# A change to a kernel

A Trainium2 kernel in raw Bass for eight cores. Each change is traced through the code before it is run; then its result is given, and at the end why.

## The inputs

From the reference program:

~~~python
kernel_name = 'mk_adaln_d1_jaxref_1024_f83685'
def setup_inputs(seed: int = 0):
    np.random.seed(seed)
    _w = jnp.asarray
    def _L0_attn_setup():
        import jax, jax.numpy as jnp
        import numpy as np
        B, S, D_IN = (4, 2048, 1024)
        D_Q = D_K = D_V = 1024
        key = jax.random.key(seed)
        ks = jax.random.split(key, 6)
        s = lambda d: 1.0 / np.sqrt(d)
        return {'x': jax.random.normal(ks[0], (B, S, D_IN), dtype=jnp.float32), 'Wk': jax.random.normal(ks[1], (D_K, D_IN), dtype=jnp.float32) * s(D_IN), 'Wq': jax.random.normal(ks[2], (D_Q, D_IN), dtype=jnp.float32) * s(D_IN), 'Wv': jax.random.normal(ks[3], (D_V, D_IN), dtype=jnp.float32) * s(D_IN), 'Wa': jax.random.normal(ks[4], (D_Q, D_K), dtype=jnp.float32) * s(D_K), 'Wb': jax.random.normal(ks[5], (D_V, D_V), dtype=jnp.float32) * s(D_V)}
    _L0_attn_in = _L0_attn_setup()
    def _L0_ffn_setup():
        import jax, jax.numpy as jnp
        import numpy as np
        BITS = 8
        LORA_RANK = 16
        LORA_ALPHA = 32
        SCALING = LORA_ALPHA / LORA_RANK
        def fake_quant_weight(w, bits=BITS):
            qmax = 2.0 ** (bits - 1) - 1
            scale = jnp.max(jnp.abs(w)) / qmax
            wq = jnp.clip(jnp.round(w / scale), -qmax - 1, qmax) * scale
            return w + jax.lax.stop_gradient(wq - w)
        def qat_lora_linear(x, W, b, A, B):
            Wq = fake_quant_weight(W)
            base = jnp.einsum('bsi,oi->bso', x, Wq) + b
            lora = jnp.einsum('bsr,or->bso', jnp.einsum('bsi,ri->bsr', x, A), B)
            return base + SCALING * lora
        key = jax.random.key(seed)
        ks = jax.random.split(key, 9)
        d, f = (1024, 4096)
        s_in = 1.0 / np.sqrt(d)
        s_ff = 1.0 / np.sqrt(f)
        return {'hidden_states': jax.random.normal(ks[0], (4, 2048, d), jnp.float32), 'W_fc': jax.random.normal(ks[1], (f, d), jnp.float32) * s_in, 'b_fc': jnp.zeros((f,), jnp.float32), 'A_fc': jax.random.normal(ks[2], (LORA_RANK, d), jnp.float32) * s_in, 'B_fc': jnp.zeros((f, LORA_RANK), jnp.float32), 'W_proj': jax.random.normal(ks[3], (d, f), jnp.float32) * s_ff, 'b_proj': jnp.zeros((d,), jnp.float32), 'A_proj': jax.random.normal(ks[4], (LORA_RANK, f), jnp.float32) * s_ff, 'B_proj': jnp.zeros((d, LORA_RANK), jnp.float32)}
    _L0_ffn_in = _L0_ffn_setup()
    _L0_c = _w((lambda *s: np.random.randn(*s).astype(np.float32) * 0.05)(4, 1024))
    _L0_wmod = _w((lambda *s: np.random.randn(*s).astype(np.float32) * 0.05)(1024, 6 * 1024) * (1024 ** -0.5))
    _d = {
        "L0_attn_x": _L0_attn_in["x"],
        "L0_attn_Wk": _L0_attn_in["Wk"],
        "L0_attn_Wq": _L0_attn_in["Wq"],
        "L0_attn_Wv": _L0_attn_in["Wv"],
        "L0_attn_Wa": _L0_attn_in["Wa"],
        "L0_attn_Wb": _L0_attn_in["Wb"],
        "L0_ffn_W_fc": _L0_ffn_in["W_fc"],
        "L0_ffn_b_fc": _L0_ffn_in["b_fc"],
        "L0_ffn_A_fc": _L0_ffn_in["A_fc"],
        "L0_ffn_B_fc": _L0_ffn_in["B_fc"],
        "L0_ffn_W_proj": _L0_ffn_in["W_proj"],
        "L0_ffn_b_proj": _L0_ffn_in["b_proj"],
        "L0_ffn_A_proj": _L0_ffn_in["A_proj"],
        "L0_ffn_B_proj": _L0_ffn_in["B_proj"],
        "L0_c": _L0_c,
        "L0_wmod": _L0_wmod,
    }
    _x0 = _d["L0_attn_x"]
    _d["L0_attn_x"] = jax.random.normal(jax.random.fold_in(jax.random.key(seed), 1), (4, 4096, 1024), dtype=_x0.dtype)
    del _x0
    return _d
~~~

## The kernel

This version passes the check below. Parts that the changes do not touch are left out, as marked.

~~~python
import numpy as np
import ml_dtypes
import concourse.bass as bass
import concourse.mybir as mybir
from concourse.bass_utils import run_bass_kernel_spmd
from concourse.alu_op_type import AluOpType as OP
from contextlib import ExitStack
F32 = mybir.dt.float32
BF16 = mybir.dt.bfloat16
AF = mybir.ActivationFunctionType
AX = mybir.AxisListType
S, OWN, D, FF, R = 4096, 2048, 1024, 4096, 16
# ... lines 13 to 21 left out
QUANT_A = [0] * 10 + [2, 2, 2, 2, 2, 2]
QUANT_B = [0] * 9 + [6, 8, 8, 8, 8, 8, 6]
I_FIN = 9
NQO = 6
# ... lines 26 to 55 stand in the diff
    _stage("wv", _c, "wv", _c + 1, len(LOADS) % 4)
N_START = len(LOADS)
RING = (0, 1, 2, 3, 8, 9)
_n = {"wm": 24, "am": 0, "qz": 0}
def _fill(kind, count):
    for _ in range(count):
        k = _n[kind]
        sem = {"wm": "mac", "am": "amx", "qz": "qz2"}[kind]
        _stage(kind, k, sem, k + 1, RING[(len(LOADS) - N_START) % 6])
        _n[kind] = k + 1
N_IT = []
for _i in range(NQT):
    _fill("am", AMAX_A[_i])
    _fill("qz", QUANT_A[_i])
    if _i == I_FIN:
        for _k in range(4):
            _stage("lo", _k, "lora", _k + 1, RING[(len(LOADS) - N_START) % 6])
    if _i >= 2:
        _fill("wm", MACS[_i])
    _fill("am", AMAX_B[_i])
    _fill("qz", QUANT_B[_i])
    N_IT.append(len(LOADS))
PLACE = {what: n for n, what in enumerate(LOADS)}
BEFORE, USES = [], []
for _m in range(len(LOADS)):
    _same = [j for j in range(_m) if SLOT[j] == SLOT[_m]]
# ... lines 82 to 92 stand in the diff
    "gmx", "amx", "amr", "amst", "amg", "fin", "lora", "qz1", "qz2",
    "qf0", "qf1", "qf2", "qf3", "qf4", "qf5", "qp0", "qp1", "qp2", "qp3", "qp4", "qp5",
    "std2", "rs2", "wf0", "wf1", "wf2", "wf3", "wf4", "wf5", "wf6", "wf7",
    "wp0", "wp1", "wp2", "wp3", "gbl", "gbs", "fx0", "fx1", "fxn", "ftr", "fh2",
# ... lines 97 to 99 left out
def build():
# ... lines 101 to 129 left out
    KF = sb("KF", 32768, BF16)
    VT = sb("VT", 32768, BF16)
    R2 = sb("R2", 8192, BF16)
    R1 = sb("R1", 8192, BF16)
    R3 = sb("R3", 8192, BF16)
    ST = sb("ST", 4096)
    XR = sb("XR", 1024)
    MA = sb("MA", 2048)
    BC = sb("BC", 2304)
    QS = sb("QS", 2048, BF16)
    idb = sb("idb", 128, BF16)
    ones = sb("ones", 128)
    epsc = sb("epsc", 1)
# ... lines 143 to 155 left out
    lcol = sb("lcol", 16)
# ... lines 157 to 160 left out
    inv2 = sb("inv2", 2)
    qsc = sb("qsc", 2)
    def stg(n):
        t = SLOT[n]
# ... lines 165 to 176 stand in the diff
    amb = BC[:, 0:256]
    ah = BC[:, 1024:1536].bitcast(BF16)
    ahT = BC[:, 1536:2048].bitcast(BF16)
    qout = [MA[:, 0:512].bitcast(BF16), MA[:, 512:1024].bitcast(BF16)] + [
        R3[:, 4096 + j * 1024:4096 + (j + 1) * 1024] for j in range(4)]
    afc = BC[:, 0:512].bitcast(BF16)
    bfcB = BC[:, 512:1024].bitcast(BF16)
    apj = BC[:, 2048:2304].bitcast(BF16)
    bpjB = MA[:, 1024:1536].bitcast(BF16)
    l1 = MA[:, 1536:1792].bitcast(BF16)
    l2 = MA[:, 1792:2048].bitcast(BF16)
    hid_tiles = [R2, R1]
    gbs_bc, gbb_bc = ST[:, 2048:3072], ST[:, 3072:4096]
    res = [MA[:, 0:1024], XR[:]]
# ... lines 191 to 201 stand in the diff
        o = half * 16384 + ic * 2048 + t0
        return KF[:, o:o + n]
    def kf_tile(kt):
        half, t0 = kt // 16, (kt % 16) * 128
# ... lines 206 to 208 left out
    def bank(b):
        return PS[:, b * 512:(b + 1) * 512]
# ... lines 211 to 214 left out
    BO, BTA, BTB = 4, 6, 7
    COL_BANK = {0: 4, 1: 5, 3: 7, 4: 7}
    sm = {n: es.enter_context(nc.semaphore("s_" + n)) for n in SEMS}
    def st_wait(e, n):
        e.wait_ge(sm["st%d" % SLOT[n]], 16 * USES[n])
# ... lines 220 to 233 left out
    def src_of(kind, k):
        if kind == "wm":
# ... lines 236 to 244 left out
        w = {"wa": wa_in, "wq": wq_in, "wk": wk_in, "wb": wbT_in}[kind]
# ... lines 246 to 254 left out
    with nc.Block() as blk:
        @blk.sync
        def _(e):
            e.dma_start(out=ccol[:], in_=ccol_in).then_inc(sm["ld0"], 16)
            e.dma_start(out=idb[:], in_=idb_in).then_inc(sm["ld0"], 16)
            e.dma_start(out=bfc[:], in_=bfc_in).then_inc(sm["ld0"], 16)
# ... lines 261 to 283 stand in the diff
                while n < N_IT[i]:
                    load(n)
                    n += 1
            all_stored(e, range(32))
# ... lines 288 to 319 left out
            vt3 = VT[:].rearrange("p (h o) -> p h o", h=32)
# ... lines 321 to 339 left out
        def _(e):
            e.memset(ones[:], 1.0)
            e.memset(epsc[:], 1e-5).then_inc(sm["kset"], 1)
            def cast(kind, c, dst):
                n = PLACE[(kind, c)]
# ... lines 345 to 347 left out
            for c in range(8):
                cast("wq", c, wq_sb)
            for c in range(8):
                cast("wk", c, wk_sb)
# ... lines 352 to 359 stand in the diff
                e.wait_ge(sm["qz2"], k + 1)
                e.dma_start(out=w_dst(k), in_=qout[k % NQO]).then_inc(sm[qstore_sem(k)], 16)
            qk = 0
            for i in range(NQT + 2):
                t = i - 2
                if i == 5:
# ... lines 366 to 372 stand in the diff
                                ).then_inc(sm["xr"], 16)
                if i == I_FIN:
                    e.wait_ge(sm["amr"], 2)
                    e.dma_start(out=am_hbm, in_=amr[:]).then_inc(sm["amst"], 16)
# ... lines 377 to 380 left out
                if t >= 0:
                    e.wait_ge(sm["x1v"], 2 * (t + 1))
                    e.dma_start(out=x1_hbm[t * 128:(t + 1) * 128, :], in_=XR[:]
# ... lines 384 to 405 left out
        def _(e):
            def mac(k):
                n = PLACE[("wm", k)]
                seg, kc = k // 8, k % 8
                st_wait(e, n)
                if kc == 0:
                    if seg >= 2:
                        e.wait_ge(sm["mpe"], seg - 1)
                    if k == 0:
                        e.wait_ge(sm["silu"], 1)
                    e.tensor_scalar(out=acc[seg % 2], in0=stg(n), scalar1=scol[:, 0:1],
                                    scalar2=None, op0=OP.mult).then_inc(sm["mac"], 1)
                else:
                    e.wait_ge(sm["mac"], k)
                    e.scalar_tensor_tensor(out=acc[seg % 2], in0=stg(n),
                                           scalar=scol[:, kc:kc + 1], in1=acc[seg % 2],
                                           op0=OP.mult, op1=OP.add).then_inc(sm["mac"], 1)
            def col_evict(seg):
                e.wait_ge(sm["mpe"], seg + 1)
                e.tensor_scalar(out=cols[SEG[seg]][:], in0=bank(COL_BANK[seg])[:, 0:8],
                                scalar1=1.0 if SEG[seg] in ("ca", "cb") else 0.0,
                                scalar2=None, op0=OP.add).then_inc(sm["mev"], 1)
            def gate_evict(seg, nself):
                e.wait_ge(sm["mpe"], seg + 1)
                e.tensor_copy(out=ga_bc, in_=pO).then_inc(sm["gmx"], 1)
                e.wait_ge(sm["gmx"], 3 * nself - 2)
                e.scalar_tensor_tensor(out=acc[seg % 2], in0=ga_bc, scalar=-1.0, in1=ga_bc,
                                       op0=OP.mult, op1=OP.max).then_inc(sm["gmx"], 1)
                e.tensor_scalar(out=ga_bc, in0=ga_bc, scalar1=0.0, scalar2=2.0, op0=OP.is_ge,
                                op1=OP.mult)
                e.wait_ge(sm["gmx"], 3 * nself - 1)
                e.tensor_scalar(out=acc[seg % 2], in0=acc[seg % 2], scalar1=0.25, scalar2=None, op0=OP.max
                                ).then_inc(sm["gmx"], 1)
                e.wait_ge(sm["gmx"], 3 * nself)
                e.scalar_tensor_tensor(out=ga_bc, in0=ga_bc, scalar=-1.0, in1=acc[seg % 2],
                                       op0=OP.add, op1=OP.mult).then_inc(sm["mev"], 1)
            def ln_stats(k):
                n = PLACE[("x", k)]
# ... lines 444 to 450 left out
            def ln_apply(k):
                n = PLACE[("x", k)]
                e.wait_ge(sm["lstd"], k + 1)
                e.reciprocal(out=rstd1[:, k:k + 1], in_=std1[:, k:k + 1]).then_inc(sm["rstd"], 1)
                e.wait_ge(sm["rstd"], k + 1)
                if k % 2 == 1:
                    e.scalar_tensor_tensor(out=nmr1[:, k:k + 1], in0=mv[:, 2 * k:2 * k + 1],
# ... lines 458 to 463 stand in the diff
                                    scalar1=mv[:, 2 * k:2 * k + 1], scalar2=rstd1[:, k:k + 1],
                                    op0=OP.subtract, op1=OP.mult).then_inc(sm["xn"], 1)
            def own_block(b):
                e.wait_ge(sm["kfe"], 4 * (b + 1))
                if b == 0:
                    e.wait_ge(sm["mev"], 2)
                if b >= 2:
                    e.wait_ge(sm["qmm"], 8 * (b - 1))
                for ic in range(8):
                    i_ = e.tensor_scalar(out=R3[:, (b % 2) * 4096 + ic * 512:
                                                (b % 2) * 4096 + (ic + 1) * 512],
                                         in0=kf(0, ic, b * 512, 512),
                                         scalar1=cols["ca"][:, ic:ic + 1],
                                         scalar2=cols["sa"][:, ic:ic + 1],
                                         op0=OP.mult, op1=OP.add)
                i_.then_inc(sm["hown"], 1)
            for k in range(4):
                ln_stats(k)
                if k >= 1:
                    ln_apply(k - 1)
            for j in range(16):
                mac(j)
                if j % 4 == 3:
                    k = 4 + j // 4
                    ln_stats(k)
                    ln_apply(k - 1)
                if j == 13:
                    col_evict(0)
            ln_apply(7)
            col_evict(1)
            own_block(0)
            for k in range(8, 32):
# ... lines 496 to 503 stand in the diff
                st_wait(e, n)
                e.tensor_reduce(out=amt[:, k:k + 1], in_=stg(n), axis=AX.X, op=OP.max,
                                apply_absolute_value=True).then_inc(sm["amx"], 1)
            def quant1(k):
                n = PLACE[("qz", k)]
# ... lines 509 to 511 left out
            def scales():
                e.wait_ge(sm["amx"], 64)
                for m in range(2):
                    e.tensor_reduce(out=amr[:, m:m + 1], in_=amt[:, m * 32:(m + 1) * 32],
                                    axis=AX.X, op=OP.max).then_inc(sm["amr"], 1)
# ... lines 517 to 530 left out
            def lora_ops():
                e.memset(l1, 0.0)
                e.memset(l2, 0.0)
                for k, (dst, w, sc) in enumerate(((afc, 1024, None), (bfcB, 1024, inv2[:, 0:1]),
                                                  (apj, 512, None), (bpjB, 1024, inv2[:, 1:2]))):
                    n = PLACE[("lo", k)]
                    st_wait(e, n)
                    if sc is None:
                        e.tensor_copy(out=dst, in_=stg(n)[:, 0:w]).then_inc(sm["lora"], 1)
# ... lines 540 to 546 stand in the diff
                                         in0=bankT(BTB)[:, ic * 128:(ic + 1) * 128],
                                         scalar1=cols["ca"][:, ic:ic + 1],
# ... lines 549 to 554 stand in the diff
                    e.tensor_tensor(out=XR[:, vc * 512:(vc + 1) * 512], in0=bank(BO + vc),
                                    in1=XR[:, vc * 512:(vc + 1) * 512], op=OP.add
                                    ).then_inc(sm["x1v"], 1)
                e.wait_ge(sm["x1v"], 2 * t + 2)
                e.bn_stats(out=bst[:, 0:6], in_=XR[:, 0:512])
                e.bn_stats(out=bst[:, 6:12], in_=XR[:, 512:1024]).then_inc(sm["bns"], 1)
                e.wait_ge(sm["bns"], 33 + t)
                e.bn_aggr(out=mv2[:, 2 * t:2 * t + 2], in_=bst[:, 0:12]).then_inc(sm["ln2"], 1)
            def sums(t):
                c, m = (t % 2) * 8, (t % 2) * 8
                e.wait_ge(sm["expB"], t + 1)
                e.scalar_tensor_tensor(out=lcol[:, c + 2:c + 3], in0=lcol[:, c:c + 1],
                                       scalar=mcol[:, m + 4:m + 5], in1=lcol[:, c + 1:c + 2],
                                       op0=OP.mult, op1=OP.add).then_inc(sm["linv"], 1)
                e.wait_ge(sm["linv"], 2 * t + 1)
                e.reciprocal(out=lcol[:, c + 3:c + 4], in_=lcol[:, c + 2:c + 3]
# ... lines 571 to 573 left out
                e.tensor_copy(out=alphaT[:, g * 1024:(g + 1) * 1024], in_=bankT(BTA)
                              ).then_inc(sm["tAe"], 1)
            mk, ak, qk = 16, 0, 0
            for i in range(NQT):
# ... lines 578 to 597 stand in the diff
                if i == 1:
                    gate_evict(2, 1)
                if i == I_FIN:
                    scales2()
                    lora_ops()
                for _j in range(MACS[i]):
                    mac(mk)
# ... lines 605 to 623 left out
                if i == 1:
                    for g in range(16):
                        e.wait_ge(sm["vmm"], (g // 2) * 2 + 2)
                        if g == 0:
                            e.wait_ge(sm["mev"], 3)
                        o = g * 512
                        e.tensor_tensor(out=wvb[:, o:o + 512],
                                        in0=bank((6, 7, 4, 5)[g % 4]),
                                        in1=ga_bc[:, (g % 2) * 512:(g % 2 + 1) * 512], op=OP.mult
# ... lines 633 to 640 stand in the diff
                    e.wait_ge(sm["ftr"], kt - 1)
                e.tensor_scalar(out=QS[:, (kt % 2) * 1024:(kt % 2 + 1) * 1024],
                                in0=ST[:, (kt % 2) * 1024:(kt % 2 + 1) * 1024],
                                scalar1=mv2[:, 2 * kt:2 * kt + 1], scalar2=rstd2[:, kt:kt + 1],
                                op0=OP.subtract, op1=OP.mult).then_inc(sm["fxn"], 1)
            def ff_evict(kt):
# ... lines 647 to 650 left out
                for ic in range(8):
                    o = ic * 512 + tt * 128
                    i_ = e.tensor_scalar(out=h2(tb)[:, o:o + 128],
# ... lines 654 to 657 left out
                i_.then_inc(sm["fh2"], 1)
            def ff_l1(tb):
                e.wait_ge(sm["l1mm"], tb + 1)
                e.tensor_copy(out=l1, in_=bank(BTA)).then_inc(sm["l1e"], 1)
# ... lines 662 to 666 left out
            ff_norm(0)
            for kt in range(4):
                if kt + 1 < 4:
# ... lines 670 to 676 stand in the diff
            e.tensor_scalar(out=gbs_bc, in0=gbs_bc, scalar1=qsc[:, 1:2], scalar2=None,
                            op0=OP.mult).then_inc(sm["gbs"], 1)
            e.wait_ge(sm["std2"], 2)
# ... lines 680 to 682 left out
            for tb in range(4):
# ... lines 684 to 686 left out
                for j in range(4):
                    e.tensor_copy(out=l2[32 * j:32 * j + 16, :],
                                  in_=bank(0)[32 * j:32 * j + 16, :]).then_inc(sm["l2e"], 1)
                for tt in range(4):
# ... lines 691 to 693 left out
                    for vc in range(2):
# ... lines 695 to 697 left out
                        e.tensor_tensor(out=tmp, in0=bank(BO + vc),
# ... lines 699 to 710 left out
        def _(e):
            e.wait_ge(sm["ld0"], 48)
            e.activation(out=scol[:], in_=ccol[:], func=AF.Silu).then_inc(sm["silu"], 1)
            def cast(kind, c, dst):
                n = PLACE[(kind, c)]
                st_wait(e, n)
                e.activation(out=dst[:, c * 1024:(c + 1) * 1024], in_=stg(n), func=AF.Copy
                             ).then_inc(sm[kind], 1)
            def std_dev(k):
                e.wait_ge(sm["lnv"], k + 1)
                e.activation(out=std1[:, k:k + 1], in_=mv[:, 2 * k + 1:2 * k + 2], func=AF.Sqrt,
                             bias=epsc[:, 0:1]).then_inc(sm["lstd"], 1)
            def keys(k):
                e.wait_ge(sm["xtr"], k + 1)
                if k == 16:
                    e.wait_ge(sm["mmm"], 16)
                e.activation(out=kf_tile(k),
                             in_=bankT(BTA + k % 2).rearrange("p (i t) -> p i t", i=8),
                             func=AF.Copy).then_inc(sm["kfe"], 1)
            def ln_apply(k):
                n = PLACE[("x", k)]
                st_wait(e, n)
                e.wait_ge(sm["nmean"], k // 2 + 1)
                if k == 17:
                    e.wait_ge(sm["t2mm"], 16)
                e.activation(out=VT[:, k * 1024:(k + 1) * 1024], in_=stg(n), func=AF.Identity,
                             scale=rstd1[:, k:k + 1], bias=nmr1[:, k:k + 1]
                             ).then_inc(sm["xnp"], 1)
# ... lines 739 to 754 stand in the diff
                             ).then_inc(sm["t2a"], 1)
            def fold2(g):
                e.wait_ge(sm["mmm"], g + 1)
                e.activation(out=m_sb[:, g * 512:(g + 1) * 512], in_=bank(g % 6), func=AF.Copy
                             ).then_inc(sm["ma"], 1)
            for c in range(8):
                cast("wa", c, wa_sb)
            for g in range(16):
                fold1(g)
            e.wait_ge(sm["kset"], 1)
            std_dev(0)
            std_dev(1)
            for g in range(16):
                fold2(g)
                if g in (1, 3):
                    std_dev(2 + g // 2)
                    ln_apply(g)
                if g >= 8 and g % 2 == 0:
                    keys((g - 8) // 2)
                if g == 10 or g == 14:
                    std_dev(4 + (g - 10) // 4)
            ln_apply(5)
            keys(4)
            std_dev(6)
            keys(5)
            std_dev(7)
            ln_apply(7)
            keys(6)
            keys(7)
            std_dev(8)
# ... lines 785 to 802 stand in the diff
                e.activation(out=alphaT[:, o:o + 1024], in_=bankT(BTA), func=AF.Copy
                             ).then_inc(sm["tBe"], 1)
            def quant2(k):
# ... lines 806 to 808 left out
                if k == 0:
                    e.wait_ge(sm["mev"], 6)
                e.activation(out=qout[k % NQO], in_=stg(PLACE[("qz", k)]), func=AF.Copy,
                             bias=-MAGIC).then_inc(sm["qz2"], 1)
            def heads(i):
# ... lines 814 to 818 left out
                e.activation(out=ah, in_=pO, func=AF.Copy, scale=lcol[:, c + 3:c + 4]
                             ).then_inc(sm["ahv"], 1)
            qk = 0
            for i in range(NQT):
# ... lines 823 to 829 left out
                e.wait_ge(sm["mA"], i + 1)
                if i >= 1:
                    e.wait_ge(sm["trA"], 2 * i)
# ... lines 833 to 851 stand in the diff
            e.activation(out=std2[:, 0:14], in_=mv2[:, 1:28:2], func=AF.Sqrt,
                         bias=epsc[:, 0:1]).then_inc(sm["std2"], 1)
            evict_b(15, 0)
            evict_b(15, 1)
            heads(15)
            for tb in range(4):
                for oc in range(32):
                    e.wait_ge(sm["fc"], tb * 32 + oc + 1)
                    if tb == 0 and oc == 0:
                        e.wait_ge(sm["pv"], 16)
                    if tb == 0 and oc == 16:
                        e.wait_ge(sm["op"], 32)
                    if tb > 0 and oc == 0:
                        e.wait_ge(sm["pj"], 8 * tb)
                    e.activation(out=hid(oc), in_=bank(oc % 8), func=AF.Gelu,
                                 bias=bfc[:, oc:oc + 1], scale=qsc[:, 0:1]
                                 ).then_inc(sm["gelu"], 1)
                if tb == 0:
                    e.wait_ge(sm["ln2"], 16)
                    e.activation(out=std2[:, 14:16], in_=mv2[:, 29:32:2], func=AF.Sqrt,
                                 bias=epsc[:, 0:1]).then_inc(sm["std2"], 1)
        @blk.tensor
        def _(e):
            def mm(out, lhsT, rhs, k, n):
                return e.matmul(out=out, lhsT=lhsT, rhs=rhs, start=(k == 0), stop=(k == n - 1))
            def t2(g, c):
                kc, h = g // 2, g % 2
                return mm(bank(g % 8), wa_sb[:, c * 1024 + kc * 128:c * 1024 + (kc + 1) * 128],
                          wq_sb[:, c * 1024 + h * 512:c * 1024 + (h + 1) * 512], c, 8)
            for c in range(8):
                e.wait_ge(sm["wa"], c + 1)
                e.wait_ge(sm["wq"], c + 1)
                for g in range(8):
                    i_ = t2(g, c)
                    if c == 7:
                        i_.then_inc(sm["t2mm"], 1)
            for g in range(8, 16):
                e.wait_ge(sm["t2a"], g - 7)
                for c in range(8):
                    i_ = t2(g, c)
                i_.then_inc(sm["t2mm"], 1)
            def tokens(k):
                e.wait_ge(sm["xnp" if k % 2 else "xn"], k // 2 + 1)
                if k == 0:
                    e.wait_ge(sm["ld0"], 48)
                if k >= 2:
                    e.wait_ge(sm["kfe"], k - 1)
                for ic in range(8):
                    i_ = e.transpose(out=bankT(BTA + k % 2)[:, ic * 128:(ic + 1) * 128],
                                     in_=VT[:, k * 1024 + ic * 128:k * 1024 + (ic + 1) * 128],
                                     identity=idb[:])
                i_.then_inc(sm["xtr"], 1)
            e.wait_ge(sm["wk"], 8)
            e.wait_ge(sm["t2a"], 16)
            for g in range(16):
# ... lines 907 to 909 left out
                for kc in range(8):
                    i_ = mm(bank(g % 6),
                            t2_sb[:, kc * 1024 + ic * 128:kc * 1024 + (ic + 1) * 128],
                            wk_sb[:, kc * 1024 + h * 512:kc * 1024 + (h + 1) * 512], kc, 8)
                i_.then_inc(sm["mmm"], 1)
                if g >= 7 and g % 2 == 1 and g < 15:
                    tokens((g - 7) // 2)
            def mod_cols(seg):
                e.wait_ge(sm["mac"], 8 * (seg + 1))
                for ic in range(8):
                    i_ = e.matmul(out=bank(COL_BANK[seg])[:, ic:ic + 1],
                                  lhsT=acc[seg % 2][:, ic * 128:(ic + 1) * 128],
                                  rhs=ones[:, 0:1], start=True, stop=True)
                i_.then_inc(sm["mpe"], 1)
            def mod_gate(seg):
                e.wait_ge(sm["mac"], 8 * (seg + 1))
                for h in range(2):
                    i_ = e.matmul(out=bank(BO + h), lhsT=ones[:],
                                  rhs=acc[seg % 2][:, h * 512:(h + 1) * 512],
                                  start=True, stop=True)
                i_.then_inc(sm["mpe"], 1)
            def vfold(ic):
                for h in range(2):
                    b_ = (6, 7, 4, 5)[(2 * ic + h) % 4]
                    for c in range(8):
                        i_ = mm(bank(b_),
                                wv_sb[:, ic * 1024 + c * 128:ic * 1024 + (c + 1) * 128],
                                wb_sb[:, c * 1024 + h * 512:c * 1024 + (h + 1) * 512], c, 8)
                    i_.then_inc(sm["vmm"], 1)
            def query_mm(n):
# ... lines 940 to 949 stand in the diff
            e.wait_ge(sm["ma"], 12)
            e.wait_ge(sm["kset"], 1)
            for k in range(4, 7):
                if k == 5:
                    mod_cols(0)
                tokens(k)
            tokens(7)
# ... lines 957 to 968 stand in the diff
                    for jb in range(4):
                        i_ = mm(bank(jb), QS[:, p * 1024 + oc * 128:p * 1024 + (oc + 1) * 128],
                                kf(half, oc, jb * 512, 512), oc, 8)
                if part == 3:
                    i_.then_inc(sm["sB" if half else "sA"], 1)
            def flip(alpha, g, sem):
                for j in range(8):
                    jb = g * 8 + j
                    i_ = e.transpose(out=bankT(BTA)[:, j * 128:(j + 1) * 128],
                                     in_=alpha[:, jb * 128:(jb + 1) * 128], identity=idb[:])
                i_.then_inc(sm[sem], 1)
            def values(i, j0, j1):
                for jc in range(j0, j1):
                    for vc in range(2):
                        i_ = mm(bank(BO + vc), alphaT[:, jc * 128:(jc + 1) * 128],
                                VT[:, jc * 1024 + vc * 512:jc * 1024 + (vc + 1) * 512], jc, 32)
                if j1 == 32:
                    i_.then_inc(sm["pv"], 1)
            def heads_t(t):
                e.wait_ge(sm["ahv"], t + 1)
                for ic in range(8):
                    i_ = e.transpose(out=bankT(BTB)[:, ic * 128:(ic + 1) * 128],
                                     in_=ah[:, ic * 128:(ic + 1) * 128], identity=idb[:])
                i_.then_inc(sm["aht"], 1)
            def out_proj(t):
                e.wait_ge(sm["ahe"], t + 1)
                for vc in range(2):
                    for ic in range(8):
# ... lines 997 to 1036 stand in the diff
                    if i >= 2:
                        e.wait_ge(sm["x1v"], 2 * (i - 1))
                    values(i - 1, 0, 16)
                e.wait_ge(sm["expA"], i + 1)
                if i == 0:
# ... lines 1042 to 1047 stand in the diff
                if i == 1:
                    values(0, 28, 32)
                    e.wait_ge(sm["wb"], 8)
                    for ic in range(8):
# ... lines 1052 to 1064 left out
            def ff_tokens(kt):
# ... lines 1066 to 1068 left out
                for ic in range(8):
                    i_ = e.transpose(out=bankT(BTA + kt % 2)[:, ic * 128:(ic + 1) * 128],
                                     in_=QS[:, (kt % 2) * 1024 + ic * 128:
                                            (kt % 2) * 1024 + (ic + 1) * 128], identity=idb[:])
                i_.then_inc(sm["ftr"], 1)
            def ff_l1(tb):
# ... lines 1075 to 1077 left out
                for ic in range(8):
                    i_ = mm(bank(BTA), afc[:, ic * 128:(ic + 1) * 128],
                            h2(tb)[:, ic * 512:(ic + 1) * 512], ic, 8)
                i_.then_inc(sm["l1mm"], 1)
            def ff_group(tb, G):
# ... lines 1083 to 1086 left out
                elif tb > 0 and G == 0:
                    e.wait_ge(sm["gelu"], n0)
                    e.wait_ge(sm["l2e"], 4 * tb)
                elif tb > 0:
# ... lines 1091 to 1093 left out
                for j in range(4):
                    e.matmul(out=bank((G * 4 + j) % 8),
                             lhsT=bfcB[32 * j:32 * (j + 1), G * 128:(G + 1) * 128],
                             rhs=l1[32 * j:32 * (j + 1), :], start=True, stop=False)
                for j in range(4):
                    oc = G * 4 + j
                    for ic in range(8):
                        o = ic * 4096 + oc * 128
                        i_ = e.matmul(out=bank(oc % 8), lhsT=KF[:, o:o + 128],
                                      rhs=h2(tb)[:, ic * 512:(ic + 1) * 512],
                                      start=False, stop=(ic == 7))
                    i_.then_inc(sm["fc"], 1)
            e.wait_ge(sm["tAe"], 32)
            e.wait_ge(sm["expB"], 16)
            flip(alphaB, 0, "trB")
            heads_t(14)
# ... lines 1110 to 1120 left out
            heads_t(15)
# ... lines 1122 to 1125 left out
            for tb in range(4):
                for hc in range(32):
                    e.wait_ge(sm["gelu"], tb * 32 + max(hc + 1, 25))
                    j = hc % 4
                    i_ = e.matmul(out=bank(0)[32 * j:32 * j + 16, :],
                                  lhsT=apj[:, hc * 16:(hc + 1) * 16], rhs=hid(hc),
                                  start=(hc < 4), stop=(hc >= 28))
                    if hc >= 28:
                        i_.then_inc(sm["l2mm"], 1)
                for tt in range(4):
                    kt = tb * 4 + tt
                    for vc in range(2):
                        if kt > 0:
                            e.wait_ge(sm["pjm"], 2 * (kt - 1) + vc + 1)
                        for hc in range(32):
# ... lines 1141 to 1143 left out
                            e.matmul(out=bank(BO + vc), lhsT=hid(hc)[:, tt * 128:(tt + 1) * 128],
                                     rhs=VT[:, o:o + 512], start=(hc == 0), stop=False)
                        if tt == 0 and vc == 0:
                            e.wait_ge(sm["l2e"], 4 * (tb + 1))
                        e.matmul(out=bank(BO + vc), lhsT=l2[:, tt * 128:(tt + 1) * 128],
# ... lines 1149 to 1162 left out
def kernel(L0_attn_x, L0_attn_Wk, L0_attn_Wq, L0_attn_Wv, L0_attn_Wa, L0_attn_Wb,
# ... lines 1164 to 1172 left out
    for j in range(4):
        for ic in range(8):
            lora[0, :, ic * 128 + 32 * j:ic * 128 + 32 * j + R] = \
                a_fc[:, ic * 128:(ic + 1) * 128].T
        for g in range(8):
            oc = 4 * g + j
            lora[1, 32 * j:32 * j + R, g * 128:(g + 1) * 128] = \
                b_fcB[oc * 128:(oc + 1) * 128, :].T
# ... lines 1181 to 1215 left out
~~~

## The check

Each version is built for the chip and then run in the instruction-level simulator with its race detector on. The run must end, and the outputs must be finite and agree with the reference within bounds. A version can fail by a data race, a semaphore race, a deadlock, NaN or inf, wrong values, a read of memory that it has not written, or a refusal by the build. The simulator fills memory that was never written with NaN and refuses most reads of bytes that still belong to an earlier tile.

## Change 1, to the kernel above

~~~diff
--- before.py
+++ after.py
@@ -26,30 +26,32 @@
 LOADS = []
 FREED = []
 SLOT = []
+RING0 = (0, 1, 2, 3, 10, 11, 12, 13, 4, 5, 6, 7)
+RING1 = (4, 5, 6, 7, 0, 1, 2, 3)
 def _stage(kind, k, sem, count, slot):
     LOADS.append((kind, k))
     FREED.append((sem, count))
     SLOT.append(slot)
-def _wm(k, ring):
-    _stage("wm", k, "mac", k + 1, len(LOADS) % ring)
-def _x(k):
-    _stage("x", k, "xnp" if k % 2 else "xn", k // 2 + 1, len(LOADS) % 8)
+def _wm(k, slot):
+    _stage("wm", k, "mac", k + 1, slot)
+def _x(k, slot):
+    _stage("x", k, "xnp" if k % 2 else "xn", k // 2 + 1, slot)
 for _c in range(8):
-    _stage("wa", _c, "wa", _c + 1, len(LOADS) % 8)
-    _stage("wq", _c, "wq", _c + 1, len(LOADS) % 8)
+    _stage("wa", _c, "wa", _c + 1, RING0[len(LOADS) % 12])
+    _stage("wq", _c, "wq", _c + 1, RING0[len(LOADS) % 12])
 for _c in range(8):
-    _stage("wk", _c, "wk", _c + 1, len(LOADS) % 8)
+    _stage("wk", _c, "wk", _c + 1, RING0[len(LOADS) % 12])
 for _k in range(4):
-    _x(_k)
+    _x(_k, RING0[len(LOADS) % 12])
 for _k in range(16):
-    _wm(_k, 8)
+    _wm(_k, RING0[len(LOADS) % 12])
     if _k % 4 == 3:
-        _x(4 + _k // 4)
+        _x(4 + _k // 4, RING0[len(LOADS) % 12])
 for _k in range(8, 32):
-    _x(_k)
+    _x(_k, RING1[len(LOADS) % 8])
 N_X = len(LOADS)
 for _k in range(8):
-    _wm(16 + _k, 4)
+    _wm(16 + _k, len(LOADS) % 4)
 for _c in range(8):
     _stage("wb", _c, "wb", _c + 1, len(LOADS) % 4)
 for _c in range(8):
@@ -82,11 +84,11 @@
     BEFORE.append(_same[-1] if _same else None)
     USES.append(len(_same) + 1)
 SEMS = (
-    "ld0", "kset", "silu", "st0", "st1", "st2", "st3", "st4", "st5", "st6", "st7", "st8", "st9",
+    "ld0", "kset", "silu", "st0", "st1", "st2", "st3", "st4", "st5", "st6", "st7", "st8", "st9", "st10", "st11", "st12", "st13",
     "wa", "wq", "wk", "wv", "wb", "mac", "mpe", "mev", "gbst",
     "t2mm", "t2a", "mmm", "ma", "vmm", "vev",
     "bns", "lnv", "lstd", "rstd", "nmean", "xn", "xnp", "xtr", "kfe", "hown", "qmm", "qev",
-    "qs0", "qs1", "qs2", "qs3", "qs4", "qs5", "qs6", "qs7", "ql0", "ql1",
+    "qb0", "qb1", "qb2", "qb3", "ql0", "ql1",
     "sA", "sB", "mA", "nm", "expA", "expB", "corr", "resc", "linv",
     "trA", "trB", "tAe", "tBe", "pv", "ahv", "aht", "ahe", "op", "x1v", "ln2",
     "xr", "x1s0", "x1s1", "x1s2", "x1s3",
@@ -165,12 +167,14 @@
         if t < 4:
             return ST[:, t * 1024:(t + 1) * 1024]
         if t < 8:
-            return R1[:, (t - 4) * 2048:(t - 3) * 2048].bitcast(F32)
-        return R3[:, (t - 8) * 2048:(t - 7) * 2048].bitcast(F32)
+            return R2[:, (t - 4) * 2048:(t - 3) * 2048].bitcast(F32)
+        if t < 10:
+            return R3[:, (t - 8) * 2048:(t - 7) * 2048].bitcast(F32)
+        return VT[:, 8192 + (t - 10) * 2048:8192 + (t - 9) * 2048].bitcast(F32)
     wa_sb, wq_sb = VT[:, 16384:24576], VT[:, 24576:32768]
     wk_sb, t2_sb = KF[:, 16384:24576], KF[:, 24576:32768]
     wb_sb, wv_sb = R3[:], R1[:]
-    m_sb, wvb = R2[:], R1[:]
+    m_sb, wvb = R1[:], R1[:]
     alphaA, alphaB, alphaT = R2[:, 0:2048], R2[:, 2048:4096], R2[:, 4096:8192]
     acc = [MA[:, 0:1024], MA[:, 1024:2048]]
     ga_bc = BC[:, 0:1024]
@@ -191,11 +195,17 @@
     tmp = BC[:, 1024:1536]
     def hid(oc):
         return hid_tiles[oc // 16][:, (oc % 16) * 512:(oc % 16 + 1) * 512]
+    def q_bank(n):
+        return n % 4 if n < 24 else 4 + n % 2
+    def tokens_after(n):
+        if n < 8:
+            return 8 + n // 2 if n % 2 == 1 else None
+        return n + 4 if n < 24 else None
     def qring(n):
         t = n % 8
         if t < 4:
-            return QS[:, t * 512:(t + 1) * 512]
-        return BC[:, 1024 + (t - 4) * 256:1024 + (t - 3) * 256].bitcast(BF16)
+            return BC[:, 1024 + t * 256:1024 + (t + 1) * 256].bitcast(BF16)
+        return XR[:, (t - 4) * 256:(t - 3) * 256].bitcast(BF16)
     def h2(tb):
         return R3[:, (tb % 2) * 4096:(tb % 2 + 1) * 4096]
     def kf(half, ic, t0, n):
@@ -261,23 +271,25 @@
             def load(n):
                 if BEFORE[n] is not None:
                     e.wait_ge(sm[FREED[BEFORE[n]][0]], FREED[BEFORE[n]][1])
-                if SLOT[n] >= 8 and BEFORE[n] is None:
+                if SLOT[n] in (8, 9) and BEFORE[n] is None:
                     e.wait_ge(sm["vmm"], 16)
                 e.dma_start(out=stg(n), in_=src_of(*LOADS[n])
                             ).then_inc(sm["st%d" % SLOT[n]], 16)
-            for n in range(N_X + 4):
+            n_q = PLACE[("x", 20)]
+            for n in range(n_q):
                 load(n)
-            for s in range(8):
-                e.wait_ge(sm["qs%d" % s], 16 * 4)
+            e.wait_ge(sm["qb0"], 16 * 8)
             for i in range(2):
                 e.dma_start(out=QS[:, i * 1024:(i + 1) * 1024], in_=q_hbm[i]
                             ).then_inc(sm["ql%d" % i], 16)
-            for n in range(N_X + 4, N_START):
+            for n in range(n_q, N_START):
                 load(n)
             n = N_START
             for i in range(NQT):
                 if i >= 1 and i + 1 < NQT:
                     e.wait_ge(sm["sB"], i)
+                    if (i + 1) % 4 == 0:
+                        e.wait_ge(sm["qb%d" % ((i + 1) // 4)], 16 * 8)
                     p = (i + 1) % 2
                     e.dma_start(out=QS[:, p * 1024:(p + 1) * 1024], in_=q_hbm[i + 1]
                                 ).then_inc(sm["ql%d" % p], 16)
@@ -352,8 +364,6 @@
             e.wait_ge(sm["qmm"], 32)
             for c in range(8):
                 cast("wb", c, wb_sb)
-            e.wait_ge(sm["xn"], 16)
-            e.wait_ge(sm["xnp"], 16)
             for c in range(8):
                 cast("wv", c, wv_sb)
             def quant_store(k):
@@ -366,7 +376,10 @@
                     e.wait_ge(sm["mev"], 6)
                     e.dma_start(out=gb_hbm, in_=ga_bc[0:1, :]).then_inc(sm["gbst"], 16)
                 if t >= 0:
-                    if t >= 1:
+                    if t == 0:
+                        for b in range(4):
+                            e.wait_ge(sm["qb%d" % b], 16 * 8)
+                    else:
                         e.wait_ge(sm["x1s%d" % ((t - 1) // 4)], 16 * ((t - 1) % 4 + 1))
                         e.wait_ge(sm["ln2"], t)
                     e.dma_start(out=XR[:], in_=x_in[t * 128:(t + 1) * 128, :]
@@ -458,6 +471,8 @@
                                            scalar=-1.0, in1=rstd1[:, k:k + 1], op0=OP.mult,
                                            op1=OP.mult).then_inc(sm["nmean"], 1)
                 else:
+                    if k == 8:
+                        e.wait_ge(sm["xnp"], 4)
                     if k == 16:
                         e.wait_ge(sm["t2mm"], 16)
                     e.tensor_scalar(out=VT[:, k * 1024:(k + 1) * 1024], in0=stg(n),
@@ -496,8 +511,8 @@
                 ln_stats(k)
                 if k > 8:
                     ln_apply(k - 1)
-                if k in (10, 14, 18):
-                    own_block({10: 1, 14: 2, 18: 3}[k])
+                if k in (9, 14, 21):
+                    own_block({9: 1, 14: 2, 21: 3}[k])
             ln_apply(31)
             def amax(k):
                 n = PLACE[("am", k)]
@@ -540,7 +555,7 @@
                     else:
                         e.tensor_scalar(out=dst, in0=stg(n)[:, 0:w], scalar1=sc, scalar2=None,
                                         op0=OP.mult).then_inc(sm["lora"], 1)
-            def head_rows(t):
+            def head_scale(t):
                 e.wait_ge(sm["aht"], t + 1)
                 for ic in range(8):
                     i_ = e.tensor_scalar(out=ahT[:, ic * 128:(ic + 1) * 128],
@@ -549,6 +564,7 @@
                                          scalar2=cols["sa"][:, ic:ic + 1],
                                          op0=OP.mult, op1=OP.add)
                 i_.then_inc(sm["ahe"], 1)
+            def residual(t):
                 e.wait_ge(sm["xr"], 16 * (t + 1))
                 for vc in range(2):
                     e.wait_ge(sm["op"], 2 * t + vc + 1)
@@ -578,20 +594,20 @@
                 m = (i % 2) * 8
                 if i >= 1:
                     sums(i - 1)
+                if i == 5:
+                    gate_evict(5, 2)
+                if i >= 2:
+                    head_scale(i - 2)
                 for _j in range(AMAX_A[i]):
                     amax(ak)
                     ak += 1
                 for _j in range(QUANT_A[i]):
                     quant1(qk)
                     qk += 1
-                if i == I_FIN:
-                    scales()
+                if i >= 2:
+                    residual(i - 2)
                 if i == 3 or i == 4:
                     col_evict(i)
-                if i == 5:
-                    gate_evict(5, 2)
-                if i >= 2:
-                    head_rows(i - 2)
                 e.wait_ge(sm["sA"], i + 1)
                 e.tensor_reduce(out=mcol[:, m:m + 1], in_=pE, axis=AX.X, op=OP.max, negate=True
                                 ).then_inc(sm["mA"], 1)
@@ -633,8 +649,11 @@
                                         ).then_inc(sm["vev"], 1)
                 evict_a(i, 0)
                 evict_a(i, 1)
+                if i == I_FIN - 1:
+                    scales()
             sums(15)
-            head_rows(14)
+            head_scale(14)
+            residual(14)
             def ff_norm(kt):
                 e.wait_ge(sm["fx%d" % (kt % 2)], 16 * (kt // 2 + 1))
                 if kt >= 2:
@@ -670,7 +689,8 @@
                     ff_norm(kt + 1)
                 ff_evict(kt)
             ff_l1(0)
-            head_rows(15)
+            head_scale(15)
+            residual(15)
             e.wait_ge(sm["gbl"], 32)
             e.tensor_tensor(out=gbb_bc, in0=gbs_bc, in1=gbb_bc, op=OP.mult).then_inc(sm["gbs"], 1)
             e.wait_ge(sm["gbs"], 1)
@@ -739,16 +759,16 @@
             def queries(n):
                 oc = n % 8
                 e.wait_ge(sm["qmm"], n + 1)
-                if n >= 8:
-                    e.wait_ge(sm["qs%d" % (n % 8)], 16 * (n // 8))
-                e.activation(out=qring(n), in_=bank(n % 4), func=AF.Copy,
+                if n >= 8 and n % 8 == 0:
+                    e.wait_ge(sm["qb%d" % (n // 8 - 1)], 16 * 8)
+                e.activation(out=qring(n), in_=bank(q_bank(n)), func=AF.Copy,
                              scale=cols["ca"][:, oc:oc + 1]).then_inc(sm["qev"], 1)
             def query_store(n):
                 b, oc = n // 8, n % 8
                 e.wait_ge(sm["qev"], n + 1)
                 e.dma_start(out=q_hbm[b * 4:(b + 1) * 4, :, oc, :].rearrange("a p q -> p a q"),
                             in_=qring(n).rearrange("p (a q) -> p a q", a=4)
-                            ).then_inc(sm["qs%d" % (n % 8)], 16)
+                            ).then_inc(sm["qb%d" % b], 16)
             def fold1(g):
                 e.wait_ge(sm["t2mm"], g + 1)
                 e.activation(out=t2_sb[:, g * 512:(g + 1) * 512], in_=bank(g % 8), func=AF.Copy
@@ -785,18 +805,22 @@
             std_dev(9)
             std_dev(10)
             ln_apply(9)
-            for n in range(32):
-                queries(n)
+            def next_tokens(k):
+                if k + 3 < 32:
+                    std_dev(k + 3)
+                if k + 2 < 32 and k % 2 == 1:
+                    ln_apply(k + 2)
+                keys(k)
+            for n in range(24):
                 if n >= 1:
                     query_store(n - 1)
-                k = n if n >= 16 else 8 + n // 2 if n % 2 == 1 else None
-                if k is not None:
-                    if k + 3 < 32:
-                        std_dev(k + 3)
-                    if k + 2 < 32 and k % 2 == 1:
-                        ln_apply(k + 2)
-                    keys(k)
-            query_store(31)
+                queries(n)
+                if tokens_after(n) is not None:
+                    next_tokens(tokens_after(n))
+            query_store(23)
+            for k in range(28, 32):
+                next_tokens(k)
+            e.activation(out=lcol[:, 15:16], in_=epsc[:, 0:1], func=AF.Exp)
             def evict_b(i, g):
                 e.wait_ge(sm["trB"], 2 * i + g + 1)
                 o = 2048 + g * 1024
@@ -833,19 +857,37 @@
                 if i >= 2:
                     e.wait_ge(sm["linv"], 2 * (i - 1))
                 if i == 0:
-                    e.wait_ge(sm["qmm"], 32)
+                    queries(24)
+                    query_store(24)
+                    queries(25)
+                    query_store(25)
+                    e.wait_ge(sm["xn"], 16)
                 e.activation(out=alphaA, in_=pE, func=AF.Exp, bias=mcol[:, m:m + 1],
                              accum_out=lcol[:, c:c + 1]).then_inc(sm["expA"], 1)
                 for _j in range(QUANT_B[i]):
                     quant2(qk)
                     qk += 1
+                if i == 0:
+                    for n in range(26, 29):
+                        queries(n)
+                        query_store(n)
                 e.wait_ge(sm["nm"], 3 * i + 3)
                 e.activation(out=mcol[:, m + 4:m + 5], in_=mcol[:, m + 3:m + 4], func=AF.Exp
                              ).then_inc(sm["corr"], 1)
+                if i == 0:
+                    queries(29)
                 if i >= 1:
                     e.wait_ge(sm["trB"], 2 * i)
                 e.activation(out=alphaB, in_=pE, func=AF.Exp, bias=mcol[:, m + 1:m + 2],
                              accum_out=lcol[:, c + 1:c + 2]).then_inc(sm["expB"], 1)
+                if i == 0:
+                    query_store(29)
+                    for n in range(30, 32):
+                        queries(n)
+                        query_store(n)
+                if i == 1:
+                    for b in range(4):
+                        e.wait_ge(sm["qb%d" % b], 16 * 8)
                 if i >= 1:
                     heads(i - 1)
             e.wait_ge(sm["ln2"], 14)
@@ -940,10 +982,12 @@
                 b, oc = n // 8, n % 8
                 if oc == 0:
                     e.wait_ge(sm["hown"], b + 1)
-                if n >= 4:
+                if n >= 4 and n < 24:
                     e.wait_ge(sm["qev"], n - 3)
+                elif n >= 26:
+                    e.wait_ge(sm["qev"], n - 1)
                 for ic in range(8):
-                    i_ = mm(bank(n % 4), m_sb[:, ic * 1024 + oc * 128:ic * 1024 + (oc + 1) * 128],
+                    i_ = mm(bank(q_bank(n)), m_sb[:, ic * 1024 + oc * 128:ic * 1024 + (oc + 1) * 128],
                             R3[:, (b % 2) * 4096 + ic * 512:(b % 2) * 4096 + (ic + 1) * 512],
                             ic, 8)
                 i_.then_inc(sm["qmm"], 1)
@@ -957,12 +1001,10 @@
             mod_cols(1)
             e.wait_ge(sm["ma"], 16)
             e.wait_ge(sm["mev"], 2)
-            for n in range(32):
+            for n in range(24):
                 query_mm(n)
-                if n >= 16:
-                    tokens(n)
-                elif n % 2 == 1:
-                    tokens(8 + n // 2)
+                if tokens_after(n) is not None:
+                    tokens(tokens_after(n))
             def scores(i, half, part):
                 p = i % 2
                 for oc in (2 * part, 2 * part + 1):
@@ -997,40 +1039,48 @@
                         i_ = mm(bank(BO + vc), ahT[:, ic * 128:(ic + 1) * 128],
                                 wvb[:, ic * 1024 + vc * 512:ic * 1024 + (vc + 1) * 512], ic, 8)
                     i_.then_inc(sm["op"], 1)
-            e.wait_ge(sm["qev"], 32)
+            e.wait_ge(sm["qev"], 24)
             e.wait_ge(sm["kfe"], 16)
             for i in range(NQT):
                 e.wait_ge(sm["ql%d" % (i % 2)], 16 * (i // 2 + 1))
-                if i >= 1:
-                    e.wait_ge(sm["expB"], i)
-                if i == 3:
-                    mod_cols(3)
-                if i == 4:
-                    e.wait_ge(sm["mev"], 4)
-                    mod_cols(4)
                 if i == 5:
                     e.wait_ge(sm["ahv"], i - 1)
                     mod_gate(5)
+                if i >= 2:
+                    heads_t(i - 2)
+                if i >= 1:
+                    e.wait_ge(sm["expB"], i)
                 scores(i, 0, 0)
+                if i == 0:
+                    tokens(28)
+                    tokens(29)
                 if i >= 1:
                     e.wait_ge(sm["tAe"], 2 * i)
                     flip(alphaB, 0, "trB")
                 scores(i, 0, 1)
-                if i >= 2:
-                    if i >= 3 and i <= 5:
-                        e.wait_ge(sm["mev"], i + 1)
-                    heads_t(i - 2)
+                if i == 0:
+                    tokens(30)
                 if i >= 1:
                     e.wait_ge(sm["tBe"], 2 * i - 1)
                     flip(alphaB, 1, "trB")
                 scores(i, 0, 2)
                 if i == 1:
+                    e.wait_ge(sm["qev"], 32)
                     mod_gate(2)
                 if i >= 2:
                     if i == 2:
                         e.wait_ge(sm["vev"], 16)
+                    if i == 5:
+                        e.wait_ge(sm["mev"], 6)
                     out_proj(i - 2)
+                if i == 3 or i == 4:
+                    mod_cols(i)
+                if i == 0:
+                    tokens(31)
                 scores(i, 0, 3)
+                if i == 0:
+                    for n in range(24, 28):
+                        query_mm(n)
                 if i >= 1:
                     if i == 1:
                         e.wait_ge(sm["gmx"], 1)
@@ -1042,6 +1092,9 @@
                     e.wait_ge(sm["kfe"], 32)
                 for part in range(4):
                     scores(i, 1, part)
+                if i == 0:
+                    for n in range(28, 32):
+                        query_mm(n)
                 if i >= 1:
                     e.wait_ge(sm["tBe"], 2 * i)
                     values(i - 1, 16, 28)
~~~

### Trace

1. The diff, hunk by hunk.
   - Staging rings: RING0 adds slots 10-13, RING1 covers 4-7 and 0-3. SEMS drops eight `qs` names and adds four `qb` and four `st`.
   - `stg`: slots 4-7 move to R2, and 10-13 are VT[8192:16384]. `m_sb` moves to R1.
   - `q_bank`, `tokens_after`; `qring` now in BC[1024:2048] and XR.
   - sync: q loads move before x20 and gate on `qb`.
   - gpsimd: the wv cast loses two waits; the XR load gains `qb` waits.
   - vector: `xnp` wait at k=8, own_block at 9/14/21, head_rows split, `scales()` moved to i=8, gate_evict(5) earlier.
   - scalar and tensor: queries 24..31 and tokens 28..31 move into attention step 0; heads_t and mod_cols move; mev waits change.

2. Ring arithmetic. wa/wq are loads 0..15, wk 16..23, x0-3 24..27, then wm0-15 with x4-7 fill 28..47. Slots 10-13 are n%12 in 4..7, so the last users are n=40..43: wm10, wm11, x6, wm12. x8 is n=48, slot 4; x31 is n=71, slot 3; x24..x27 are slots 4..7. The semaphore count does not grow: eight out, eight in. Each slot reload waits on `FREED[BEFORE[n]]`, and readers wait `16 * USES[n]`.

3. Do LayerNorm rows overwrite slots 10-13 early? Row k=8 goes to VT[8192:9216], slot 10. Its last reader, mac(10), is on vector, and mac(11) waited `mac` 11 before row 8 is issued. Row 9 is written by scalar after `nmean` 5, which vector raises after mac(15). x6 in slot 12 (rows 12, 13) is read by vector's own earlier xn, which vector's `rstd` 13 wait covers before row 12; scalar's row 13 waits `nmean` 7, later in vector's FIFO. Rows 0-7 and the wa/wq copies (VT from 16384) do not touch this range. Closed.

4. R2 against alpha. expA at i=0 writes R2[0:2048], slot 4, last x24, read by vector. Scalar waits `e.wait_ge(sm["xn"], 16)` first, which also covers x26. x25 and x27 were read by scalar itself before expA, and its `keys(25)` and `keys(27)`, also before expA, wait `xtr`, which tensor raises after waiting `xnp` for those reads; alphaT's slot 6 half is written by vector only after `trA`, its slot 7 half by scalar after `trB`, both downstream of expA. The order holds.

5. R1: m_sb is written by fold2, read by queries to n=31, then overwritten by the wv cast. Does the removed `xn`/`xnp` pair leave it open? Those waits guarded x staging in R1, which is gone; `e.wait_ge(sm["qmm"], 32)` earlier on that queue covers both R3 and R1.

6. qring and q_hbm. n=0..3 use BC[1024:2048], 4..7 XR. queries(8) waits `qb0` 128, 16 waits `qb1`, 24 waits `qb2`; each is the full sum of eight DMAs, so an intermediate count meets nothing. query_store(7) precedes queries(8) on scalar, store 23 precedes 24. The first ah write, heads(0) at i=1, follows waits on all four `qb`; gpsimd's XR load at t=0 does as well; ahT follows aht. Query tiles 0 and 1 load after `qb0`; tiles 2 and 3 belong to that same block, and tile 4 waits `qb1` at i=3. QS is no longer a ring.

7. Could the preamble deadlock? own_block(1) at k=9 needs kfe 8, and scalar reaches keys(7) needing stats only to 7. own_block(2) at k=14 needs kfe 12: keys(11) at n=7 first runs std_dev(14), whose stats were just issued, and ln_apply(13), whose nmean 7 is issued. Its qmm 8 needs only hown 1. own_block(3) at k=21 needs kfe 16 (std_dev(18), ln_apply(17)) and qmm 16: n=15 needs hown 2, qev 12 and tokens(18), with xn 10 done. sync's `qb0` wait blocks x20 on; qb0 needs stats to 14 only. No cycle.

8. Step 0 of attention. Before scores, `qev` 24 frees banks 0-3. tokens(28..31) use banks 6/7 under kfe k-1; scalar runs keys(28..31) before the first expA, and vector does not intervene. Queries 24, 25 take banks 4, 5, last evicted under mev 2; 26 waits qev 25, 27 waits 26. Scalar does 24, 25, expA, 26, 27, then waits query 28. Tensor meanwhile waits expA 1 and kfe 32, runs the B scores, and issues 28 (qev 27). 29 and 30 need qev 28 and 29, 31 needs qev 30, supplied by queries(29) after corr, which needs only vector's `nm`. queries(30), (31) follow expB. It drains. mod_gate(2) waits qev 32 before banks 4/5 are rewritten.

9. heads_t now leads each iteration in bank 7. At i=2 the `vev` 16 wait comes only later: does heads_t(0) overwrite a vfold bank before eviction? Vector's evict_a(1,0) sits after the vev loop, so the i=1 alphaA flips must follow vfold. Both flips share bank BTA, so the second needs the first evicted. The tensor lines between are left out; the old order already forces this, and evict_a(1,0) is behind all vev reads in vector's strict FIFO.

10. The dropped mev waits at i=3..5. mod_cols(3) follows out_proj(1), which waited `ahe` 2, so bank 7 is read. At i=4 heads_t(2) rewrites bank 7 unguarded by mev; tensor waited expA 4 in i=3, scalar's expA waited mA 4, and vector issues mA after col_evict(3). The same chain covers col_evict(4) before heads_t(3). Under the Trainium skill's PSUM page a same-bank overlap would be a collision, but this chain orders it. mod_gate(5) waits ahv 4 (pO read), and out_proj(3) waits mev 6.

11. Head split: head_scale(t) rewrites ahT; out_proj(t-1) finished because residual(t-1) waited op an iteration earlier. col_evict waits mpe 4 or 5, which tensor reaches without mA of that step. The gate's acc is read before mpe 6.

12. `scales()` at the end of i=8 waits `amx` 64. Formerly it ran in i=9 after AMAX_A[9]. AMAX_A and AMAX_B stand in left-out lines; if AMAX_A[9] were nonzero, vector would wait on its own later work. Printed lines do not show that; QUANT starts with QUANT_B[9], consistent with amax finished earlier. amb in BC[0:256] comes after mev 6, and gpsimd's gb store is issued at i=5.

13. Small operands: lcol[:,15:16] lies outside columns c..c+3 for c=0 and 8; epsc was waited through kset. Residual end calls keep their order. No new operand is on an illegal engine.

14. Weighing: no printed line gives a failure. The riskiest new access is heads_t into bank 7 at i=2 and 4, closed by the vector FIFO behind tAe and mA. What stays open is the unseen AMAX_A[9]. The forecast is a pass.

Verdict before the run: it passes the check (chance of passing: 82 in 100).

### Result

The version passed the check.

## Why change 1 passed

A near version deadlocked:

~~~text
DeadlockException: Deadlock detected!
simulate(): machine quiescent with 5 timeline(s) still parked — deadlock:
  Core 0: DVE waits for ACT, ACT waits for DVE.
  Core 0: DVE is stuck at I-1221 (EventSemaphore, just before kernel.py:488): s_kfe (Sem140) is 11 and must be >= 12. ACT I-3050 (Activation, kernel.py:747) would add 1, but comes 6 instructions after I-3044, where ACT is stuck; 20 more instructions would add to it.
[cut]
~~~

From that version to this one:

~~~diff
--- before.py
+++ after.py
@@ -512,6 +512,6 @@
                 if k > 8:
                     ln_apply(k - 1)
-                if k in (9, 13, 20):
-                    own_block({9: 1, 13: 2, 20: 3}[k])
+                if k in (9, 14, 21):
+                    own_block({9: 1, 14: 2, 21: 3}[k])
             ln_apply(31)
             def amax(k):
@@ -813,7 +813,7 @@
                 keys(k)
             for n in range(24):
-                queries(n)
                 if n >= 1:
                     query_store(n - 1)
+                queries(n)
                 if tokens_after(n) is not None:
                     next_tokens(tokens_after(n))
~~~

The tightest place is the preamble loop between VectorE and ScalarE. `own_block(2)` waits `kfe` 12, whose twelfth count is `keys(11)`, issued in `next_tokens(11)` at n=7. There `std_dev(14)` comes first and waits `lnv` 15, so VectorE must issue `ln_stats(14)` before it stops. `if k in (9, 14, 21):` does that; `ln_apply(13)`, run at k=14, also supplies `nmean` 7.

In the near version `own_block(2)` stood at k=13, before `ln_stats(14)`. The message fits: DVE stops at `s_kfe` 11, and ACT is parked at I-3044, six instructions ahead of I-3050. Counting back over the printed calls, those six begin at the `lnv` wait of `std_dev(14)`. The message does not print which count ACT awaits, but it says that ACT waits for DVE, and among the printed calls only that wait lies six instructions before `keys(11)`'s activation. Twenty further increments match `keys(12)` to `keys(31)`.

A second cycle follows from the code: `queries(8)` waits `qb0` 128, and the eighth addition of 16 comes from `query_store(7)`. Issued after `queries(8)`, it leaves 112. The version puts the store first; the near run stopped before n=8, so this cycle alone is not run.

The rule, from the code and the message: each engine's wait must be met by work not queued behind that wait in the cycle.

On a chip. No chip run of this version is shown, and a pass in the simulator leaves that open.

The trace in hindsight. The forecast was right. Step 7 decided it: it placed `std_dev(14)` and `nmean` 7 ahead of `keys(11)`, the chain the near run broke. Step 6 named the other order, "query_store(7) precedes queries(8)".

Step 7 is false in "Its qmm 8 needs only hown 1": `query_mm(7)` also waits `qev` 4 and sits behind `tokens(10)`, which waits `xn` 6 and `kfe` 9. VectorE issues the sixth `xn` at k=11 and ScalarE runs `keys(8)` at n=1, so no cycle follows. Step 8's "vector does not intervene" is too strong: `std_dev(31)` ahead of `keys(28)` waits `lnv` 32, `ln_apply(31)` waits `nmean` 16 and `tokens(30)` waits `xn` 16. VectorE supplies all three in its preamble, before it waits `sA`, so no cycle follows there either.

Steps 9 and 12 rested on left-out lines. The pass settles, for the simulator, the doubt about `amx` 64 in `scales()` at i=8 and the bank 7 order at i=2.

To carry over. When a block that waits on another engine's count moves to a different loop trip, list what that engine must run before the awaited increment, look-ahead such as `std_dev(k + 3)` included, and check that no wait there is fed, directly or through another engine, by work queued behind the block. When per-slot semaphores become one per group, check that the group's last store is issued before the wait for the full sum on the same queue.
